# A change to a kernel

A Trainium2 kernel in Tile. Each change is traced through the code before it is run; then its result is given, and at the end why.

## The inputs

From the reference program:

~~~python
kernel_name = 'mk_seq_postln_d2_jaxref_r8_0ca6f2'
~~~

The reference program's inputs, by name, type and shape:

~~~text
L0_attn_x: float32 [8, 512, 128]
L0_attn_W_qkv: float32 [384, 128]
L0_attn_b_qkv: float32 [384]
L0_attn_W_out: float32 [128, 128]
L0_attn_b_out: float32 [128]
L0_ffn_w_gate: float32 [352, 128]
L0_ffn_w_up: float32 [352, 128]
L0_ffn_w_down: float32 [128, 352]
L1_attn_W_qkv: float32 [384, 128]
L1_attn_b_qkv: float32 [384]
L1_attn_W_proj: float32 [128, 128]
L1_attn_b_proj: float32 [128]
L1_ffn_wqkv: float32 [2, 128, 1536]
L1_ffn_q_scale: float32 [2, 64]
L1_ffn_k_scale: float32 [2, 64]
L1_ffn_wo: float32 [2, 512, 128]
L1_ffn_ln_g: float32 [2, 128]
L1_ffn_ln_b: float32 [2, 128]
L1_ffn_w1: float32 [2, 128, 682]
L1_ffn_b1: float32 [2, 682]
L1_ffn_w2: float32 [2, 341, 128]
L1_ffn_b2: float32 [2, 128]
~~~

## The kernel

This version passes the check below. Parts that the changes do not touch are left out, as marked.

~~~python
from contextlib import ExitStack
import numpy as np
import concourse.bass as bass
import concourse.tile as tile
from concourse import mybir
from concourse._compat import with_exitstack
F32 = mybir.dt.float32
F32R = mybir.dt.float32r
BF16 = mybir.dt.bfloat16
I32 = mybir.dt.int32
AF = mybir.ActivationFunctionType
ALU = mybir.AluOpType
AX = mybir.AxisListType
PSUM = bass.MemoryType.PSUM
P = 128
B, S, D = 8, 512, 128
NT = S // P
G = 4
LN_EPS = 1e-5
C_ID, C_TRI, C_SEL, C_MASK0, C_MASK, C_ROT = 0, 128, 256, 512, 640, 768
C_ALL = C_ROT + 4 * NT * 64
W_Q, W_K, W_V, W_O, W_ALL = 0, 128, 256, 384, 512
NI = 352
F_ALL = 2 * 3 * P + NI
I_CH = [(0, 128), (128, 128), (256, 96)]
HID = 341
H_CH = [(0, 128), (128, 128), (256, 85)]
HEADS, DH, INNER = 8, 64, 512
@with_exitstack
def body(ctx, tc, x, consts, rows, wa0, wa1, acols, bo, wf, wqkv, wo, w1, w2, cols, b2r, qs, ks, out):
    nc = tc.nc
    outer = ctx.enter_context(tc.tile_pool(name="outer", bufs=1))
    xn = outer.tile([P, B * NT, D], F32, name="xn")
    xs = outer.tile([P, B * NT, D], F32, name="xs")
    cst = outer.tile([P, C_ROT], F32, name="cst")
    acol = outer.tile([P, 2, 4], F32, name="acol")
    rowq = outer.tile([16, S], F32R, name="rowq")
    rowk = outer.tile([17, S], F32R, name="rowk")
    sel = outer.tile([P, 2 * P], BF16, name="sel")
    tri = outer.tile([P, P], BF16, name="tri")
    wa = [outer.tile([P, W_ALL], F32, name=f"wa{i}") for i in range(2)]
    wqkv_s = outer.tile([P, 2, 3 * INNER], F32, name="wqkv_s")
    wo_s = outer.tile([P, 2, 4, D], F32, name="wo_s")
    w1_s = outer.tile([P, 2, 2 * HID], F32, name="w1_s")
    w2_s = outer.tile([P, 2, 3, D], F32, name="w2_s")
    cols_s = outer.tile([P, 2, 8], F32, name="cols_s")
    stats = outer.tile([P, B * NT, 2], F32, name="stats")
# ... lines 48 to 52 left out
    half = outer.tile([P, NT], F32, name="half")
    nc.vector.memset(half, -0.5)
    ident = cst[:, C_ID : C_ID + P]
    nc.vector.tensor_copy(sel, cst[:, C_SEL : C_SEL + 2 * P])
    nc.vector.tensor_copy(tri, cst[:, C_TRI : C_TRI + P])
    with tc.tile_pool(name="rw", bufs=1) as once:
        raw = once.tile([17, 2, S], F32, name="raw")
# ... lines 60 to 62 left out
    held = lambda **k: tc.keep_in_program_order(nc.sync.dma_start(**k))
    def load_late():
        for b in range(1, B):
            held(out=xn[:, b * NT : (b + 1) * NT, :], in_=xv[:, b])
        held(out=cst[:, C_MASK0:C_ROT], in_=consts[:, C_MASK0:C_ROT])
        held(out=wa[1], in_=wa1)
        held(out=wqkv_s, in_=wqkv.rearrange("l p f -> p l f"))
        held(out=wo_s, in_=wo.rearrange("l (c p) d -> p l c d", p=P))
        held(out=w1_s, in_=w1.rearrange("l p f -> p l f"))
        held(out=w2_s, in_=w2.rearrange("l (c p) d -> p l c d", p=P))
        held(out=cols_s, in_=cols)
    def add_and_stats(pool, ps, base, b, c0, n):
        i0 = b * NT + c0
        nc.vector.tensor_tensor(xs[:, i0 : i0 + n, :], ps, base[:, i0 : i0 + n, :], ALU.add)
        bn = pool.tile([P, n, 6], F32, tag="bn", name="bn", bufs=2)
        for c in range(n):
            nc.vector.bn_stats(bn[:, c, :], xs[:, i0 + c, :])
        for c in range(n):
            nc.vector.bn_aggr(stats[:, i0 + c, :], bn[:, c, :])
    def layernorm(pool, b, on_act=False):
        r = pool.tile([P, NT], F32, tag="rstd", name="rstd", bufs=2)
        nc.gpsimd.tensor_scalar_add(r, stats[:, b * NT : (b + 1) * NT, 1], LN_EPS)
        nc.gpsimd.tensor_tensor(r, r, half, ALU.pow)
        if on_act:
            m = pool.tile([P, NT], F32, tag="mr", name="mr", bufs=2)
            nc.gpsimd.tensor_tensor(m, stats[:, b * NT : (b + 1) * NT, 0], r, ALU.mult)
            nc.gpsimd.tensor_scalar_mul(m, m, -1.0)
            for c in range(NT):
                i = b * NT + c
                nc.scalar.activation(xn[:, i, :], xs[:, i, :], AF.Identity, bias=m[:, c : c + 1], scale=r[:, c : c + 1])
            return
        for c in range(NT):
            i = b * NT + c
            nc.gpsimd.tensor_scalar(
                xn[:, i, :], xs[:, i, :], stats[:, i, 0:1], r[:, c : c + 1], ALU.subtract, ALU.mult
            )
    def attention(li, alibi, qs_, ks_, late=None):
        w, col = wa[li], acol[:, li]
        mm = lambda *a, **k: tc.keep_in_program_order(nc.tensor.matmul(*a, **k))
        tr = lambda *a, **k: tc.keep_in_program_order(nc.tensor.transpose(*a, **k))
        with ExitStack() as st:
            pool = lambda name, bufs, **k: st.enter_context(tc.tile_pool(name=f"{name}{li}", bufs=bufs, **k))
            const, work = pool("ac", 1), pool("aw", 2)
            dram = pool("ad", 2, space=bass.MemoryType.DRAM)
            p_s, p_t, p_av = pool("as", 3, space=PSUM), pool("at", 4, space=PSUM), pool("aav", 1, space=PSUM)
            bank = lambda name: p_t.tile([P, S], F32, tag="t", name=name)
            bvb = const.tile([P, P], F32, name="bvb")
            nc.vector.tensor_copy(bvb, col[:, 3:4].broadcast_to([P, P]))
            crow = const.tile([P, P], F32, name="crow")
            nc.scalar.dma_start(out=crow, in_=bo[li].partition_broadcast(P))
            qb = const.tile([P, 1], F32, name="qb")
            nc.vector.tensor_tensor(qb, col[:, 0:1], col[:, 1:2], ALU.mult)
            va = []
            for i in range(2):
                v = const.tile([P, NT, 16, 32], F32, name=f"va{i}")
                nc.gpsimd.memset(v, 0.0)
                nc.gpsimd.memset(v[:, :, :, 8:9], 1.0)
                va.append(v)
            def begin_x(b, h):
                ps = bank("xt_ps")
                for c in range(NT):
                    tr(ps[:, c * P : (c + 1) * P], xn[:, b * NT + c, :], ident)
                h["xT"] = work.tile([P, S], F32, tag="xT", name="xT", bufs=1)
                nc.vector.tensor_copy(h["xT"], ps)
            def begin_qk(b, h, n):
                ps = bank("qk_ps")
                mm(ps, lhsT=w[:, n * P : (n + 1) * P], rhs=h["xT"], start=True, stop=True)
                t = work.tile([P, S], F32, tag=f"x{n}", name="x", bufs=1)
                if n == 0:
                    nc.scalar.activation(t, ps, AF.Identity, bias=qb, scale=col[:, 0:1])
                else:
                    nc.scalar.activation(t, ps, AF.Identity, bias=col[:, 2:3])
                parts = work.tile([P, 2, S], F32R, tag=f"hl{n}", name="parts", bufs=1)
                hi, lo = parts[:, 0, :], parts[:, 1, :]
                nc.gpsimd.tensor_copy(hi, t)
                nc.gpsimd.tensor_tensor(lo, t, hi.bitcast(F32), ALU.subtract)
                far = dram.tile([2, 2, 64, S], F32R, tag=f"far{n}", name="far")
                for j in range(2):
                    nc.sync.dma_start(
                        out=far[j].bitcast(F32).rearrange("a c t -> c a t"), in_=parts[64 * j : 64 * j + 64].bitcast(F32)
                    )
                h["far", n] = far
            def load_qk(b, h, n, part):
                dst, pp = (qs_, ks_)[n][b % 2], slice(4 * part, 4 * part + 4)
                for j in range(2):
                    both = h["far", n][j].bitcast(F32).rearrange("a (p d) t -> a d p t", d=8)
                    for r in range(4):
                        at = 64 * j + 8 * r
                        nc.sync.dma_start(
                            out=dst[at : at + 8, pp].bitcast(F32), in_=both[r // 2 if n == 0 else r % 2][:, pp]
                        )
            def begin_v(b, h):
                h["o"] = work.tile([P, NT, P], F32, tag="o", name="o", bufs=3)
                ps = bank("v_ps").rearrange("p (c d) -> p c d", c=NT)
                for c in range(NT):
                    mm(ps[:, c, :], lhsT=h["xT"][:, c * P : (c + 1) * P], rhs=w[:, W_V : W_V + P], start=True, stop=True)
                nc.scalar.copy(va[b % 2][:, :, :, 0:8], ps.rearrange("p c (h d) -> p c h d", d=8))
            def with_bias(b):
                for c in range(NT):
                    nc.gpsimd.tensor_tensor(xs[:, b * NT + c, :], xn[:, b * NT + c, :], crow, ALU.add)
            def corrected(ps, lo, at, stop):
                for a in range(2):
                    for j in range(2):
                        r = slice(64 * j, 64 * j + 64)
                        mm(
                            ps[j][:, lo + 64 * a : lo + 64 * a + 64], lhsT=sel[r, a * P : (a + 1) * P],
                            rhs=tri[r, at : at + 64], start=False, stop=stop and a == 1, skip_group_check=True,
                        )
            def step(u, i, v, k):
                if u:
                    blk, pp = i // 2, i % 2
                    p, lo = 2 * u["g"] + pp, (i // 2) * P
                    q, kk = qs_[u["b"] % 2], ks_[u["b"] % 2]
                    ps = [p_s.tile([P, S], F32, tag="s", name="s_ps") for j in range(2)]
                    for j in range(2):
                        r = slice(64 * j, 64 * j + 63)
                        mm(
                            ps[j], lhsT=q[r, p, lo : lo + P], rhs=kk[r, p, :], start=True, stop=not alibi,
                            skip_group_check=True,
                        )
                if v:
                    vp, vlo = 2 * v["g"] + k % 2, (k // 2) * P
                    q, kk = qs_[v["b"] % 2], ks_[v["b"] % 2]
                    ts = [bank("t_ps") for j in range(2)]
                    for j in range(2):
                        r = slice(64 * j, 64 * j + 64)
                        mm(
                            ts[j], lhsT=kk[r, vp, vlo : vlo + P], rhs=q[r, vp, :], start=True, stop=not alibi,
                            skip_group_check=True,
                        )
                if u:
                    if alibi:
                        corrected(ps, lo, 0, True)
                    if i == 0:
                        u["m"] = work.tile([P, 2, 2, NT], F32, tag="m", name="m")
                    for j in range(2):
                        nc.vector.tensor_reduce(u["m"][:, j, pp, blk : blk + 1], ps[j], AX.X, ALU.max)
                if v:
                    if alibi:
                        corrected(ts, vlo, 64, True)
                    for j in range(2):
                        e = work.tile([P, S], F32, tag="e", name="e", bufs=13)
                        nc.scalar.activation(e, ts[j], AF.Exp, scale=float(SLOPES[2 * vp + j]) if alibi else 1.0)
                        v["e"].append(e)
            def shift(u):
                ps = bank("m_ps")[0:16, 0:P]
                tr(ps, u["m"].rearrange("p j a c -> p (j a c)"), ident)
                mt = work.tile([16, P], F32R, tag="mt", name="mt")
                nc.scalar.copy(mt, ps)
                q, g = qs_[u["b"] % 2], u["g"]
                for j in range(2):
                    at = 64 * j + 63
                    nc.gpsimd.dma_start(
                        out=q[at : at + 1, 2 * g : 2 * g + 2, :].bitcast(F32).rearrange("o a (c t) -> o (a c) t", t=P),
                        in_=mt[8 * j : 8 * j + 8, :].bitcast(F32),
                    )
            def values(u, blk):
                if blk == 0:
                    u["av"] = p_av.tile([P, S], F32, tag="av", name="av")
                for r in range(4):
                    mm(
                        u["av"][32 * r : 32 * r + 32, :], lhsT=va[u["b"] % 2][:, blk, 4 * u["g"] + r, :],
                        rhs=u["e"][4 * blk + r], start=(blk == 0), stop=(blk == NT - 1),
                    )
                if blk == NT - 1:
                    u["avs"] = work.tile([P, S], F32, tag="avs", name="avs")
                    nc.scalar.copy(u["avs"], u["av"])
            def divide(u):
# ... lines 231 to 233 left out
                den = work.tile([P, NT, 4], F32, tag="den", name="den")
                nc.vector.reciprocal(den, ps[:, :, :, 8])
                g = u["g"]
                nc.vector.tensor_tensor(
                    u["h"]["o"][:, :, g * 32 : (g + 1) * 32].rearrange("p c (r d) -> p c r d", d=8),
                    ps[:, :, :, 0:8],
                    den.unsqueeze(3).broadcast_to([P, NT, 4, 8]),
                    ALU.mult,
                )
                u["e"] = u["av"] = u["avs"] = None
            def end_o(h):
                ps = bank("ot_ps")
                for c in range(NT):
                    tr(ps[:, c * P : (c + 1) * P], h["o"][:, c, :], ident)
                h["oT"] = work.tile([P, S], F32, tag="oT", name="oT", bufs=1)
                nc.vector.tensor_copy(h["oT"], ps)
            def end_y(b, h):
                ps = bank("y_ps").rearrange("p (c d) -> p c d", c=NT)
                for c in range(NT):
                    mm(
                        ps[:, c, :], lhsT=h["oT"][:, c * P : (c + 1) * P], rhs=w[:, W_O : W_O + P], start=True, stop=True
                    )
                add_and_stats(work, ps, xs, b, 0, NT)
                layernorm(work, b)
            LAG, NU = 16, 2 * NT
            todo = {}
            later = lambda s, f, *a: todo.setdefault(s, []).append((f, a))
            batch, units = [{} for _ in range(B)], []
            for n in range(B * G):
                b, g = divmod(n, G)
                units.append({"b": b, "g": g, "h": batch[b], "e": []})
                s, z = n * NU, n * NU + LAG
                later(s + 9, shift, units[n])
                later(z + 12, divide, units[n])
                for blk in range(NT):
                    later(z + 2 * blk + 4, values, units[n], blk)
                if g == 0 and b + 1 < B:
                    early = max(s - 10, 1)
                    later(early, begin_x, b + 1, batch[b + 1])
                    later(early + 2, begin_qk, b + 1, batch[b + 1], 0)
                    later(early + 4, begin_qk, b + 1, batch[b + 1], 1)
                    for part in range(2):
                        for j in range(2):
                            later(s + 6 + 12 * part + 2 * j, load_qk, b + 1, batch[b + 1], j, part)
                    later(s + 20, begin_v, b + 1, batch[b + 1])
                    later(s + 20, with_bias, b + 1)
                if g == G - 1:
                    later(z + 15, end_o, batch[b])
                    later(z + 18, end_y, b, batch[b])
            begin_x(0, batch[0])
            begin_qk(0, batch[0], 0)
            begin_qk(0, batch[0], 1)
            for part in range(2):
                for j in range(2):
                    load_qk(0, batch[0], j, part)
            begin_v(0, batch[0])
            ps = bank("c_ps")[:, 0:P]
            mm(ps, lhsT=bvb, rhs=w[:, W_O : W_O + P], start=True, stop=True)
            nc.vector.tensor_tensor(crow, ps, crow, ALU.add)
            with_bias(0)
            if late:
                late()
            for s in range(B * G * NU + LAG + 20):
                n, i = divmod(s, NU)
                m, k = divmod(s - LAG, NU)
                step(units[n] if n < B * G else None, i, units[m] if 0 <= m < B * G else None, k)
                for f, a in todo.pop(s, []):
                    f(*a)
            assert not todo
    def ffn0():
        with ExitStack() as st:
            pool = lambda name, bufs, **k: st.enter_context(tc.tile_pool(name=f"f{name}", bufs=bufs, **k))
            const, work = pool("c", 1), pool("w", 2)
            p_g, p_t = pool("g", 2, space=PSUM), pool("t", 4, space=PSUM)
            def quantized(src, n, tag):
                nb = n // 16
                blocks = lambda t: t.rearrange("p (n k) -> p n k", k=16)
                over = lambda t: t.unsqueeze(2).broadcast_to([P, nb, 16])
                tile_ = lambda name, w: work.tile([P, w], F32, tag=f"{name}{tag}", name=name)
                sc, inv, y, m = tile_("sc", nb), tile_("inv", nb), tile_("y", n), tile_("m", n)
                nc.vector.tensor_reduce(sc, blocks(src), AX.X, ALU.max, apply_absolute_value=True)
                nc.vector.tensor_scalar(sc, sc, float(np.float32(1.0) / np.float32(6.0)), 1e-12, ALU.mult, ALU.max)
                nc.vector.reciprocal(inv, sc)
                nc.vector.tensor_scalar_mul(inv, inv, 1.0 - 2.0**-23)
                nc.gpsimd.tensor_tensor(blocks(y), blocks(src), over(inv), ALU.mult)
                nc.vector.tensor_single_scalar(m.bitcast(I32), y.bitcast(I32), 0x7F800000, ALU.bitwise_and)
                nc.vector.tensor_scalar(m, m, 1.0, 1.5 * 2.0**22, ALU.max, ALU.mult)
                nc.vector.tensor_tensor(y, y, m, ALU.add)
                nc.vector.tensor_tensor(y, y, m, ALU.subtract)
                nc.gpsimd.tensor_tensor(blocks(y), blocks(y), over(sc), ALU.mult)
                return y
            wgu = const.tile([P, 2, NI], F32, name="wgu")
            wd = const.tile([P, 3, D], F32, name="wd")
            wraw = const.tile([P, F_ALL], F32, name="wraw")
            nc.sync.dma_start(out=wraw, in_=wf)
            for j in range(2):
                wq = quantized(wraw[:, j * 3 * P : (j + 1) * 3 * P], 3 * P, "w")
                ps = p_t.tile([P, 3 * P], F32, tag="tr", name="w_ps")
                for c in range(3):
                    nc.tensor.transpose(ps[:, c * P : (c + 1) * P], wq[:, c * P : (c + 1) * P], ident)
                nc.scalar.copy(wgu[:, j, :], ps[:, 0:NI])
            wq = quantized(wraw[:, 6 * P : F_ALL], NI, "w")
            ps = p_t.tile([P, 3, P], F32, tag="tr", name="wd_ps")
            for c, (at, n) in enumerate(I_CH):
                nc.tensor.transpose(ps[0:n, c, :], wq[:, at : at + n], ident)
            for c, (at, n) in enumerate(I_CH):
                nc.scalar.copy(wd[0:n, c, :], ps[0:n, c, :])
            def begin(b):
                return quantized(xn[:, b * NT : (b + 1) * NT, :].rearrange("p c d -> p (c d)"), S, "x")
            def gated(b, xq):
                ps = p_t.tile([P, S], F32, tag="tr", name="xq_ps")
                for c in range(NT):
                    nc.tensor.transpose(ps[:, c * P : (c + 1) * P], xq[:, c * P : (c + 1) * P], ident)
                xqT = work.tile([P, S], F32, tag="xqT", name="xqT")
                nc.scalar.copy(xqT, ps)
                hq = []
                for half in range(2):
                    h = work.tile([P, 2, NI], F32, tag="h", name="h")
                    for t in range(2):
                        c = 2 * half + t
                        gp = p_g.tile([P, NI], F32, tag="g", name="gp")
                        up = p_g.tile([P, NI], F32, tag="u", name="up")
                        for j, ps in enumerate((gp, up)):
                            nc.tensor.matmul(
                                ps, lhsT=xqT[:, c * P : (c + 1) * P], rhs=wgu[:, j, :], start=True, stop=True
                            )
                        si = work.tile([P, NI], F32, tag="si", name="si")
                        nc.scalar.activation(si, gp, AF.Silu)
                        nc.vector.tensor_tensor(h[:, t, :], up, si, ALU.mult)
                    hq.append(quantized(h.rearrange("p t i -> p (t i)"), 2 * NI, "h"))
                return hq
            def down(b, hq):
                for half in range(2):
                    hT = work.tile([P, 3, 2, P], F32, tag="hT", name="hT")
                    for c, (at, n) in enumerate(I_CH):
                        ps = p_t.tile([P, 2, P], F32, tag="tr", name="hq_ps")
                        for t in range(2):
                            nc.tensor.transpose(ps[0:n, t, :], hq[half][:, t * NI + at : t * NI + at + n], ident)
                        nc.scalar.copy(hT[0:n, c], ps[0:n])
                    yp = p_t.tile([P, 2, D], F32, tag="tr", name="yp")
                    for t in range(2):
                        for c, (at, n) in enumerate(I_CH):
                            nc.tensor.matmul(
                                yp[:, t, :], lhsT=hT[0:n, c, t, :], rhs=wd[0:n, c, :], start=(c == 0), stop=(c == 2)
                            )
                    add_and_stats(work, yp, xn, b, 2 * half, 2)
                layernorm(work, b, on_act=True)
            xq = begin(0)
            before = None
            for b in range(B):
                hq = gated(b, xq)
                if b + 1 < B:
                    xq = begin(b + 1)
                if before:
                    down(*before)
                before = (b, hq)
            down(*before)
    def ffn1():
        mm = lambda *a, **k: tc.keep_in_program_order(nc.tensor.matmul(*a, **k))
        tr = lambda *a, **k: tc.keep_in_program_order(nc.tensor.transpose(*a, **k))
        act = lambda *a, **k: tc.keep_in_program_order(nc.scalar.activation(*a, **k))
        copy = lambda *a: tc.keep_in_program_order(nc.scalar.copy(*a))
        with ExitStack() as st:
            pool = lambda name, bufs, **k: st.enter_context(tc.tile_pool(name=f"l{name}", bufs=bufs, **k))
            const = pool("c", 1)
            p_qk, p_s, p_b = pool("q", 1, space=PSUM), pool("s", 1, space=PSUM), pool("b", 4, space=PSUM)
            bank = lambda name: p_b.tile([P, S], F32, tag="b", name=name)
            tiles = lambda t: t.rearrange("p (c d) -> p c d", c=NT)
            heads = lambda t: t.rearrange("p (h d) -> p h d", h=HEADS)
            PAD, K = 64, 2 * B
            tab = const.tile([P, 2, 2, 2, NT, DH], F32, name="tab")
            identb = const.tile([P, P], BF16, name="identb")
            nc.vector.tensor_copy(identb, ident)
            mask = const.tile([P, 2, 4, P], BF16, name="mask")
            for i, at in enumerate((C_MASK0, C_MASK)):
                nc.vector.tensor_copy(mask[:, i], cst[:, at : at + P].unsqueeze(1).broadcast_to([P, 4, P]))
            b2 = const.tile([P, 2, D], F32, name="b2")
            for l in range(2):
                nc.sync.dma_start(out=b2[:, l, :], in_=b2r[l].partition_broadcast(P))
            kTs = []
            for i in range(2):
                t = const.tile([P, 4, PAD + S], F32, name=f"kT{i}")
                nc.gpsimd.memset(t[:, :, 0:PAD], 0.0)
                kTs.append(t)
            with tc.tile_pool(name="lr", bufs=1) as once:
                rot = once.tile([P, 4, NT, DH], F32, name="rot")
                nc.sync.dma_start(out=rot.rearrange("p a c d -> p (a c d)"), in_=consts[:, C_ROT:C_ALL])
                sc = once.tile([P, 2, 2, DH], F32, name="sc")
# ... lines 422 to 447 left out
            def shifted(src, name):
                h = work.tile([P, NT, D], F32, tag=name, name=name, bufs=1)
                nc.gpsimd.memset(h[0:1, 0, 64:128], 0.0)
                for at, n in ((0, 112), (112, 15)):
                    nc.sync.dma_start(out=h[at + 1 : at + 1 + n, :, 64:128], in_=src[at : at + n, :, 64:128])
                nc.sync.dma_start(out=h[0:1, 1:NT, 64:128], in_=src[P - 1 : P, 0 : NT - 1, 64:128])
                nc.sync.dma_start(out=h[:, :, 0:64], in_=src[:, :, 0:64])
                return h
            def transposed(src, name, bufs):
                ps = bank(name)
                for c in range(NT):
                    tr(ps[:, c * P : (c + 1) * P], src[:, c, :], ident)
                t = work.tile([P, S], F32, tag=name, name=name, bufs=bufs)
                copy(t, ps)
                return t
            def rows_of(k):
                return slice((k % B) * NT, (k % B + 1) * NT)
            def proj(k, c, h):
                l = k // B
                if c == 0:
                    item[k]["ss"] = work.tile([P, NT, 2 * HEADS], F32, tag="ss", name="ss")
                ps = p_qk.tile([P, 2, INNER], F32, tag="qk", name="qk_ps")
# ... lines 470 to 474 left out
                sq = work.tile([P, 2 * INNER], F32, tag="sq", name="sq", bufs=1)
                act(sq, ps.rearrange("p n f -> p (n f)"), AF.Square)
                r = work.tile([P, 2, INNER], F32, tag="r", name="r", bufs=6)
                t2 = work.tile([P, 2, INNER], F32, tag="t2", name="t2")
# ... lines 479 to 495 left out
            def inverse_root(k):
                ss = item[k]["ss"].rearrange("p c h -> p (c h)")
                y, t = (work.tile([P, NT * 2 * HEADS], F32, tag=n, name=n) for n in ("nrm", "nt"))
                nc.vector.tensor_scalar_max(ss, ss, 1e-24)
                nc.vector.tensor_single_scalar(y.bitcast(I32), ss.bitcast(I32), 1, ALU.logical_shift_right)
                nc.vector.tensor_single_scalar(y.bitcast(I32), y.bitcast(I32), 0x7FFFFFFF, ALU.bitwise_xor)
                nc.vector.tensor_scalar_mul(y, y, 1.8352575e-20)
                for i in range(3):
                    nc.vector.scalar_tensor_tensor(t, ss, -0.5, y, ALU.mult, ALU.mult)
                    nc.vector.tensor_tensor(t, t, y, ALU.mult)
                    nc.vector.scalar_tensor_tensor(y, t, 1.5, y, ALU.add, ALU.mult)
                item[k]["nrm"] = y.rearrange("p (c n h) -> p c n h", c=NT, n=2)
            def k_norm(k, c, h):
                r = h["r"]
                nc.gpsimd.tensor_tensor(
                    heads(r[:, 1]), heads(r[:, 1]), item[k]["nrm"][:, c, 1, :].unsqueeze(2).broadcast_to([P, HEADS, DH]),
                    ALU.mult,
                )
            def operands(k, c, h):
                r = h.pop("r")
                h["qT"] = work.tile([P, 4, P], F32, tag="qT", name="qT")
                for n, dst in ((0, h["qT"]), (1, kTs[k % 2][:, :, PAD + c * P : PAD + (c + 1) * P])):
                    ps = tiles(bank("t_ps"))
                    for i in range(4):
                        tr(ps[:, i, :], r[:, n, i * P : (i + 1) * P], ident)
                    copy(dst, ps)
            def scores(k, c, h):
                kT, qT = kTs[k % 2], h.pop("qT")
                sp = [p_s.tile([P, 4, P], F32, tag=f"s{s}", name="sp") for s in range(2)]
# ... lines 525 to 535 left out
                m = work.tile([P, 2, 4], F32, tag="m", name="m")
# ... lines 537 to 541 left out
                pw = work.tile([P, 2, 4, P], F32, tag="pw", name="pw", bufs=3)
                den = work.tile([P, 2, 4], F32, tag="den", name="den")
# ... lines 544 to 555 left out
            def v_of(k, c, h):
# ... lines 557 to 561 left out
                v = work.tile([P, INNER], F32, tag="v", name="v", bufs=4)
                even = work.tile([P, INNER], F32, tag="ve", name="ve", bufs=4)
# ... lines 564 to 571 left out
            def weights_T(k, c, h):
                pw = h.pop("pw")
                h["pT"] = work.tile([P, 2, 4, P], F32, tag="pT", name="pT")
                for s in range(2):
                    ps = tiles(bank("p_ps"))
                    for pr in range(4):
                        tr(ps[:, pr, :], pw[:, s, pr, :], ident)
                    nc.vector.tensor_copy(h["pT"][:, s], ps)
            def values(k, c, h):
# ... lines 581 to 591 left out
                h["oT"] = work.tile([P, 4, P], F32, tag="oT", name="oT")
# ... lines 593 to 612 left out
            def normed(k):
                l, h = k // B, shifted(xs[:, rows_of(k), :], "hn")
                x = xs[:, rows_of(k), :]
                st_ = work.tile([P, NT, 2], F32, tag="st", name="st")
                bn = work.tile([P, NT, 6], F32, tag="bnh", name="bnh")
# ... lines 618 to 621 left out
                r = work.tile([P, NT], F32, tag="rh", name="rh")
# ... lines 623 to 632 left out
            def normed_T(k):
                item[k]["nT"] = transposed(item[k].pop("hn"), "nT", 1)
            def geglu(k):
                l, nT = k // B, item[k]["nT"]
                u = work.tile([P, 3, S], F32, tag="u", name="u", bufs=2)
                for c, (at, n) in enumerate(H_CH):
                    gp, ap = bank("gp"), bank("ap")
                    for ps, o in ((gp, HID), (ap, 0)):
                        mm(ps[0:n], lhsT=w1_s[:, l, o + at : o + at + n], rhs=nT, start=True, stop=True)
                    act(u[0:n, c, :], gp[0:n], AF.Gelu, bias=cols_s[0:n, l, 3 + c : 4 + c])
                    nc.vector.scalar_tensor_tensor(
                        u[0:n, c, :], ap[0:n], cols_s[0:n, l, c : c + 1], u[0:n, c, :], ALU.add, ALU.mult
                    )
                item[k]["u"] = u
            def finished(b):
                bn = work.tile([P, NT, 6], F32, tag="bnf", name="bnf")
                for c in range(NT):
                    nc.vector.bn_stats(bn[:, c, :], xs[:, b * NT + c, :])
                for c in range(NT):
                    nc.vector.bn_aggr(stats[:, b * NT + c, :], bn[:, c, :])
                layernorm(work, b)
                nc.sync.dma_start(out=ov[:, b], in_=xn[:, b * NT : (b + 1) * NT, :])
            ov = out.rearrange("b (c p) d -> p b c d", p=P)
            def load(k):
                item[k]["h"] = shifted((xs if k >= B else xn)[:, rows_of(k), :], "hq")
            def load_T(k):
                item[k]["hT"] = transposed(item[k].pop("h"), "hT", 3)
            LAST = NT * K
            def at_(j, f):
                if 0 <= j < LAST:
                    f(*divmod(j, NT), chunk[j])
            load(0)
            load_T(0)
            for t in range(LAST + 15):
# ... lines 667 to 672 left out
                at_(t, proj)
                if c == 1 and 0 <= k - 3 < K:
                    normed_T(k - 3)
                if c == 2 and 0 <= k - 3 < K:
                    geglu(k - 3)
                if c == 3 and k + 1 < K:
                    load_T(k + 1)
                at_(t - 5, scores)
                sums(t - 8, t - 15)
                at_(t - 7, values)
                if c == 3 and 0 <= k - 2 < K:
                    normed(k - 2)
    with tc.tile_pool(name="ops", bufs=1) as ops:
        qs_, ks_ = ([ops.tile([P, 8, S], F32R, name=f"{n}{i}") for i in range(2)] for n in "qk")
        for i in range(2):
            nc.vector.memset(qs_[i].bitcast(F32), 0.0)
            nc.gpsimd.memset(ks_[i].bitcast(F32), 0.0)
        def constant_rows(i, start):
            for j in range(2):
                for t, at, src in ((ks_[i], 63, rowk[16:17]), (qs_[i], 32, rowq), (ks_[i], 32, rowk[0:16])):
                    n = src.shape[0]
                    start(
                        out=t[64 * j + at : 64 * j + at + n].bitcast(F32),
                        in_=src.bitcast(F32).unsqueeze(1).broadcast_to([n, 8, S]),
                    )
        def first_late():
            constant_rows(1, held)
            load_late()
        constant_rows(0, nc.sync.dma_start)
        attention(0, True, qs_, ks_, first_late)
        for i in range(2):
            for j in range(2):
                nc.gpsimd.memset(ks_[i][64 * j + 32 : 64 * j + 48].bitcast(F32), 0.0)
        ffn0()
        attention(1, False, qs_, ks_)
    ffn1()
SLOPES = np.power(np.float32(2.0), np.float32(8.0) * np.arange(0, -16, -1, dtype=np.float32) / np.float32(16)).astype(
    np.float32
)
def _constants():
    p, f = np.arange(P)[:, None], np.arange(P)[None, :]
    c = np.zeros((P, C_ALL), np.float32)
    c[:, C_ID : C_ID + P] = p == f
    i = p % 64
# ... lines 717 to 722 left out
    c[:, C_MASK0 : C_MASK0 + P] = np.where(seen & ((p >= 64) | (f >= 64)), 0.0, -1e30)
    half = np.arange(0, DH, 2, dtype=np.float32)
    inv_freq = np.float32(1.0) / np.float32(10000.0) ** (half / np.float32(DH))
    t = np.arange(S, dtype=np.float32)
    freqs = (t[:, None] * inv_freq[None, :]).astype(np.float64)
    base = (half + np.float32(0.4 * DH)) / np.float32(1.4 * DH)
    power = (t - S // 2) / np.float32(32.0)
    scale = base.astype(np.float64)[None, :] ** power.astype(np.float64)[:, None]
    cos, sin = np.cos(freqs), np.sin(freqs)
    for n, sc in enumerate((8.0 * scale, 1.0 / scale)):
        for k, (a, z) in enumerate(((cos, cos), (-sin, sin))):
            tab = np.concatenate([a * sc, z * sc], 1).reshape(NT, P, DH).transpose(1, 0, 2)
            at = C_ROT + (2 * n + k) * NT * DH
            c[:, at : at + NT * DH] = tab.reshape(P, NT * DH)
    at, blk = np.arange(S) - S // 2, np.arange(S) // 64
# ... lines 738 to 744 left out
def _attention_layout(w_qkv, b_qkv, w_out):
    order = np.arange(P).reshape(8, 2, 8).transpose(1, 0, 2).reshape(-1)
    w = np.zeros((P, W_ALL), np.float32)
    w[:, W_Q : W_Q + P] = w_qkv[0:P][order].T
    w[:, W_K : W_K + P] = w_qkv[P : 2 * P][order].T
    w[:, W_V : W_V + P] = w_qkv[2 * P :].T
    w[:, W_O : W_O + P] = w_out.T
    c = np.zeros((P, 4), np.float32)
    c[:, 1], c[:, 2], c[:, 3] = b_qkv[0:P][order], b_qkv[P : 2 * P][order], b_qkv[2 * P :]
    return w, c, order // 8
def kernel(**inputs):
# ... lines 756 to 759 left out
    wa, acols = [], []
# ... lines 761 to 765 left out
    wf = np.zeros((P, F_ALL), np.float32)
    for n, name in enumerate(("L0_ffn_w_gate", "L0_ffn_w_up")):
        for c, (at, rows) in enumerate(I_CH):
# ... lines 769 to 774 left out
        for c, (at, n) in enumerate(H_CH):
# ... lines 776 to 786 left out
    args = [nc.dram_tensor(k, v.shape, mybir.dt.from_np(v.dtype), kind="ExternalInput").ap() for k, v in given.items()]
    args.append(nc.dram_tensor("out", (B, S, D), F32, kind="ExternalOutput").ap())
# ... lines 789 to 793 left out
~~~

## The check

Each version is built for the chip and then run in the instruction-level simulator with its race detector on. The run must end, and the outputs must be finite and agree with the reference within bounds. A version can fail by a data race, a semaphore race, a deadlock, NaN or inf, wrong values, a read of memory that it has not written, or a refusal by the build. The simulator fills memory that was never written with NaN and refuses most reads of bytes that still belong to an earlier tile. Tile gives a tile its slot at its first write; tiles of one tag take their slots in the order in which the code first writes them, while other ready work may be reordered; a deadlock over slots is found when the kernel is built.

## Change 1, to the kernel above

~~~diff
--- before.py
+++ after.py
@@ -96,7 +96,83 @@
             nc.gpsimd.tensor_scalar(
                 xn[:, i, :], xs[:, i, :], stats[:, i, 0:1], r[:, c : c + 1], ALU.subtract, ALU.mult
             )
-    def attention(li, alibi, qs_, ks_, late=None):
+    def quantized(src, n, y, m, dst, small):
+        nb = n // 16
+        blocks = lambda t: t.rearrange("p (n k) -> p n k", k=16)
+        over = lambda t: t.unsqueeze(2).broadcast_to([P, nb, 16])
+        sc, inv = (small.tile([P, 2 * NI // 16], F32, tag=t, name=t, bufs=n_)[:, 0:nb] for t, n_ in (("sc", 2), ("inv", 1)))
+        nc.vector.tensor_reduce(sc, blocks(src), AX.X, ALU.max, apply_absolute_value=True)
+        nc.vector.tensor_scalar(sc, sc, float(np.float32(1.0) / np.float32(6.0)), 1e-12, ALU.mult, ALU.max)
+        nc.vector.reciprocal(inv, sc)
+        nc.vector.tensor_scalar_mul(inv, inv, 1.0 - 2.0**-23)
+        nc.gpsimd.tensor_tensor(blocks(y), blocks(src), over(inv), ALU.mult)
+        nc.scalar.activation(m, y, AF.Abs)
+        nc.vector.tensor_scalar(m, m, 1.5, 2.0**22, ALU.max, ALU.mult)
+        nc.vector.tensor_tensor(y, y, m, ALU.add)
+        nc.vector.tensor_tensor(y, y, m, ALU.subtract)
+        nc.gpsimd.tensor_tensor(blocks(dst), blocks(y), over(sc), ALU.mult)
+    def tokens(b):
+        return xs[:, b * NT : (b + 1) * NT, :].rearrange("p c d -> p (c d)")
+    def quantize_tokens(b, y, m, small):
+        quantized(xn[:, b * NT : (b + 1) * NT, :].rearrange("p c d -> p (c d)"), S, y, m, tokens(b), small)
+    def quantize_weights(piece, small, bank):
+        for j in range(3):
+            n = 3 * P if j < 2 else NI
+            raw, y, m = piece(), piece(), piece()
+            nc.sync.dma_start(out=raw[:, 0:n], in_=wf[:, 3 * P * j : 3 * P * j + n])
+            quantized(raw[:, 0:n], n, y[:, 0:n], m[:, 0:n], y[:, 0:n], small)
+            ps = bank("w_ps")
+            if j < 2:
+                for c in range(3):
+                    nc.tensor.transpose(ps[:, c * P : (c + 1) * P], y[:, c * P : (c + 1) * P], ident)
+                nc.scalar.copy(wgu[:, j, :], ps[:, 0:NI])
+            else:
+                for c, (at, n) in enumerate(I_CH):
+                    nc.tensor.transpose(ps[0:n, c * P : (c + 1) * P], y[:, at : at + n], ident)
+                for c, (at, n) in enumerate(I_CH):
+                    nc.scalar.copy(wd[0:n, c, :], ps[0:n, c * P : (c + 1) * P])
+    def operand_steps(li, qs_, ks_, va, mm, tr, bank, work, dram, qb):
+        w, col = wa[li], acol[:, li]
+        def begin_x(b, h):
+            ps = bank("xt_ps")
+            for c in range(NT):
+                tr(ps[:, c * P : (c + 1) * P], xn[:, b * NT + c, :], ident)
+            h["xT"] = work.tile([P, S], F32, tag="xT", name="xT", bufs=1)
+            nc.vector.tensor_copy(h["xT"], ps)
+        def begin_qk(b, h, n):
+            ps = bank("qk_ps")
+            mm(ps, lhsT=w[:, n * P : (n + 1) * P], rhs=h["xT"], start=True, stop=True)
+            t = work.tile([P, S], F32, tag=f"x{n}", name="x", bufs=1)
+            if n == 0:
+                nc.scalar.activation(t, ps, AF.Identity, bias=qb, scale=col[:, 0:1])
+            else:
+                nc.scalar.activation(t, ps, AF.Identity, bias=col[:, 2:3])
+            parts = work.tile([P, 2, S], F32R, tag=f"hl{n}", name="parts", bufs=1)
+            hi, lo = parts[:, 0, :], parts[:, 1, :]
+            nc.gpsimd.tensor_copy(hi, t)
+            nc.gpsimd.tensor_tensor(lo, t, hi.bitcast(F32), ALU.subtract)
+            far = dram.tile([2, 2, 64, S], F32R, tag=f"far{n}", name="far")
+            for j in range(2):
+                nc.sync.dma_start(
+                    out=far[j].bitcast(F32).rearrange("a c t -> c a t"), in_=parts[64 * j : 64 * j + 64].bitcast(F32)
+                )
+            h["far", n] = far
+        def load_qk(b, h, n, part):
+            dst, pp = (qs_, ks_)[n][b % 2], slice(4 * part, 4 * part + 4)
+            for j in range(2):
+                both = h["far", n][j].bitcast(F32).rearrange("a (p d) t -> a d p t", d=8)
+                for r in range(4):
+                    at = 64 * j + 8 * r
+                    nc.sync.dma_start(
+                        out=dst[at : at + 8, pp].bitcast(F32), in_=both[r // 2 if n == 0 else r % 2][:, pp]
+                    )
+        def begin_v(b, h):
+            ps = bank("v_ps").rearrange("p (c d) -> p c d", c=NT)
+            for c in range(NT):
+                mm(ps[:, c, :], lhsT=h["xT"][:, c * P : (c + 1) * P], rhs=w[:, W_V : W_V + P], start=True, stop=True)
+            nc.scalar.copy(va[b % 2][:, :, :, 0:8], ps.rearrange("p c (h d) -> p c h d", d=8))
+        return begin_x, begin_qk, load_qk, begin_v
+    def attention(li, alibi, qs_, ks_, va, batch, late=None, tail=None):
         w, col = wa[li], acol[:, li]
         mm = lambda *a, **k: tc.keep_in_program_order(nc.tensor.matmul(*a, **k))
         tr = lambda *a, **k: tc.keep_in_program_order(nc.tensor.transpose(*a, **k))
@@ -110,53 +186,11 @@
             nc.vector.tensor_copy(bvb, col[:, 3:4].broadcast_to([P, P]))
             crow = const.tile([P, P], F32, name="crow")
             nc.scalar.dma_start(out=crow, in_=bo[li].partition_broadcast(P))
-            qb = const.tile([P, 1], F32, name="qb")
-            nc.vector.tensor_tensor(qb, col[:, 0:1], col[:, 1:2], ALU.mult)
-            va = []
-            for i in range(2):
-                v = const.tile([P, NT, 16, 32], F32, name=f"va{i}")
-                nc.gpsimd.memset(v, 0.0)
-                nc.gpsimd.memset(v[:, :, :, 8:9], 1.0)
-                va.append(v)
-            def begin_x(b, h):
-                ps = bank("xt_ps")
-                for c in range(NT):
-                    tr(ps[:, c * P : (c + 1) * P], xn[:, b * NT + c, :], ident)
-                h["xT"] = work.tile([P, S], F32, tag="xT", name="xT", bufs=1)
-                nc.vector.tensor_copy(h["xT"], ps)
-            def begin_qk(b, h, n):
-                ps = bank("qk_ps")
-                mm(ps, lhsT=w[:, n * P : (n + 1) * P], rhs=h["xT"], start=True, stop=True)
-                t = work.tile([P, S], F32, tag=f"x{n}", name="x", bufs=1)
-                if n == 0:
-                    nc.scalar.activation(t, ps, AF.Identity, bias=qb, scale=col[:, 0:1])
-                else:
-                    nc.scalar.activation(t, ps, AF.Identity, bias=col[:, 2:3])
-                parts = work.tile([P, 2, S], F32R, tag=f"hl{n}", name="parts", bufs=1)
-                hi, lo = parts[:, 0, :], parts[:, 1, :]
-                nc.gpsimd.tensor_copy(hi, t)
-                nc.gpsimd.tensor_tensor(lo, t, hi.bitcast(F32), ALU.subtract)
-                far = dram.tile([2, 2, 64, S], F32R, tag=f"far{n}", name="far")
-                for j in range(2):
-                    nc.sync.dma_start(
-                        out=far[j].bitcast(F32).rearrange("a c t -> c a t"), in_=parts[64 * j : 64 * j + 64].bitcast(F32)
-                    )
-                h["far", n] = far
-            def load_qk(b, h, n, part):
-                dst, pp = (qs_, ks_)[n][b % 2], slice(4 * part, 4 * part + 4)
-                for j in range(2):
-                    both = h["far", n][j].bitcast(F32).rearrange("a (p d) t -> a d p t", d=8)
-                    for r in range(4):
-                        at = 64 * j + 8 * r
-                        nc.sync.dma_start(
-                            out=dst[at : at + 8, pp].bitcast(F32), in_=both[r // 2 if n == 0 else r % 2][:, pp]
-                        )
-            def begin_v(b, h):
+            begin_x, begin_qk, load_qk, begin_v = operand_steps(li, qs_, ks_, va, mm, tr, bank, work, dram, qb[:, li : li + 1])
+            begun = len(batch)
+            batch += [{} for _ in range(B - begun)]
+            def hold_o(h):
                 h["o"] = work.tile([P, NT, P], F32, tag="o", name="o", bufs=3)
-                ps = bank("v_ps").rearrange("p (c d) -> p c d", c=NT)
-                for c in range(NT):
-                    mm(ps[:, c, :], lhsT=h["xT"][:, c * P : (c + 1) * P], rhs=w[:, W_V : W_V + P], start=True, stop=True)
-                nc.scalar.copy(va[b % 2][:, :, :, 0:8], ps.rearrange("p c (h d) -> p c h d", d=8))
             def with_bias(b):
                 for c in range(NT):
                     nc.gpsimd.tensor_tensor(xs[:, b * NT + c, :], xn[:, b * NT + c, :], crow, ALU.add)
@@ -258,7 +292,7 @@
             LAG, NU = 16, 2 * NT
             todo = {}
             later = lambda s, f, *a: todo.setdefault(s, []).append((f, a))
-            batch, units = [{} for _ in range(B)], []
+            units = []
             for n in range(B * G):
                 b, g = divmod(n, G)
                 units.append({"b": b, "g": g, "h": batch[b], "e": []})
@@ -267,7 +301,7 @@
                 later(z + 12, divide, units[n])
                 for blk in range(NT):
                     later(z + 2 * blk + 4, values, units[n], blk)
-                if g == 0 and b + 1 < B:
+                if g == 0 and begun <= b + 1 < B:
                     early = max(s - 10, 1)
                     later(early, begin_x, b + 1, batch[b + 1])
                     later(early + 2, begin_qk, b + 1, batch[b + 1], 0)
@@ -277,70 +311,47 @@
                             later(s + 6 + 12 * part + 2 * j, load_qk, b + 1, batch[b + 1], j, part)
                     later(s + 20, begin_v, b + 1, batch[b + 1])
                     later(s + 20, with_bias, b + 1)
+                if g == 0:
+                    later(s + 20 if b else s, hold_o, batch[b])
                 if g == G - 1:
                     later(z + 15, end_o, batch[b])
                     later(z + 18, end_y, b, batch[b])
-            begin_x(0, batch[0])
-            begin_qk(0, batch[0], 0)
-            begin_qk(0, batch[0], 1)
-            for part in range(2):
-                for j in range(2):
-                    load_qk(0, batch[0], j, part)
-            begin_v(0, batch[0])
+            if not begun:
+                begin_x(0, batch[0])
+                begin_qk(0, batch[0], 0)
+                begin_qk(0, batch[0], 1)
+                for part in range(2):
+                    for j in range(2):
+                        load_qk(0, batch[0], j, part)
+                begin_v(0, batch[0])
             ps = bank("c_ps")[:, 0:P]
             mm(ps, lhsT=bvb, rhs=w[:, W_O : W_O + P], start=True, stop=True)
             nc.vector.tensor_tensor(crow, ps, crow, ALU.add)
-            with_bias(0)
+            for b in range(max(begun, 1)):
+                with_bias(b)
             if late:
-                late()
+                late(lambda: work.tile([P, S], F32, tag="e", name="e", bufs=13), work, bank)
             for s in range(B * G * NU + LAG + 20):
                 n, i = divmod(s, NU)
                 m, k = divmod(s - LAG, NU)
                 step(units[n] if n < B * G else None, i, units[m] if 0 <= m < B * G else None, k)
                 for f, a in todo.pop(s, []):
                     f(*a)
+                if tail and s >= B * G * NU and (s - B * G * NU) % 3 == 0:
+                    t = (s - B * G * NU) // 3
+                    tail(t, work.tile([P, 2, S], F32R, tag=f"hl{t % 2}", name="parts", bufs=1).bitcast(F32), work)
             assert not todo
-    def ffn0():
+    def ffn0(qs_, ks_, va, batch):
         with ExitStack() as st:
             pool = lambda name, bufs, **k: st.enter_context(tc.tile_pool(name=f"f{name}", bufs=bufs, **k))
-            const, work = pool("c", 1), pool("w", 2)
+            work, dram = pool("w", 2), pool("d", 2, space=bass.MemoryType.DRAM)
             p_g, p_t = pool("g", 2, space=PSUM), pool("t", 4, space=PSUM)
-            def quantized(src, n, tag):
-                nb = n // 16
-                blocks = lambda t: t.rearrange("p (n k) -> p n k", k=16)
-                over = lambda t: t.unsqueeze(2).broadcast_to([P, nb, 16])
-                tile_ = lambda name, w: work.tile([P, w], F32, tag=f"{name}{tag}", name=name)
-                sc, inv, y, m = tile_("sc", nb), tile_("inv", nb), tile_("y", n), tile_("m", n)
-                nc.vector.tensor_reduce(sc, blocks(src), AX.X, ALU.max, apply_absolute_value=True)
-                nc.vector.tensor_scalar(sc, sc, float(np.float32(1.0) / np.float32(6.0)), 1e-12, ALU.mult, ALU.max)
-                nc.vector.reciprocal(inv, sc)
-                nc.vector.tensor_scalar_mul(inv, inv, 1.0 - 2.0**-23)
-                nc.gpsimd.tensor_tensor(blocks(y), blocks(src), over(inv), ALU.mult)
-                nc.vector.tensor_single_scalar(m.bitcast(I32), y.bitcast(I32), 0x7F800000, ALU.bitwise_and)
-                nc.vector.tensor_scalar(m, m, 1.0, 1.5 * 2.0**22, ALU.max, ALU.mult)
-                nc.vector.tensor_tensor(y, y, m, ALU.add)
-                nc.vector.tensor_tensor(y, y, m, ALU.subtract)
-                nc.gpsimd.tensor_tensor(blocks(y), blocks(y), over(sc), ALU.mult)
-                return y
-            wgu = const.tile([P, 2, NI], F32, name="wgu")
-            wd = const.tile([P, 3, D], F32, name="wd")
-            wraw = const.tile([P, F_ALL], F32, name="wraw")
-            nc.sync.dma_start(out=wraw, in_=wf)
-            for j in range(2):
-                wq = quantized(wraw[:, j * 3 * P : (j + 1) * 3 * P], 3 * P, "w")
-                ps = p_t.tile([P, 3 * P], F32, tag="tr", name="w_ps")
-                for c in range(3):
-                    nc.tensor.transpose(ps[:, c * P : (c + 1) * P], wq[:, c * P : (c + 1) * P], ident)
-                nc.scalar.copy(wgu[:, j, :], ps[:, 0:NI])
-            wq = quantized(wraw[:, 6 * P : F_ALL], NI, "w")
-            ps = p_t.tile([P, 3, P], F32, tag="tr", name="wd_ps")
-            for c, (at, n) in enumerate(I_CH):
-                nc.tensor.transpose(ps[0:n, c, :], wq[:, at : at + n], ident)
-            for c, (at, n) in enumerate(I_CH):
-                nc.scalar.copy(wd[0:n, c, :], ps[0:n, c, :])
-            def begin(b):
-                return quantized(xn[:, b * NT : (b + 1) * NT, :].rearrange("p c d -> p (c d)"), S, "x")
-            def gated(b, xq):
+            mm, tr = nc.tensor.matmul, nc.tensor.transpose
+            bank = lambda name: p_t.tile([P, S], F32, tag="tr", name=name)
+            begin_x, begin_qk, load_qk, begin_v = operand_steps(1, qs_, ks_, va, mm, tr, bank, work, dram, qb[:, 1:2])
+            temps = lambda n: (work.tile([P, n], F32, tag=f"{t}{n}", name=t) for t in "ym")
+            def gated(b):
+                xq = tokens(b)
                 ps = p_t.tile([P, S], F32, tag="tr", name="xq_ps")
                 for c in range(NT):
                     nc.tensor.transpose(ps[:, c * P : (c + 1) * P], xq[:, c * P : (c + 1) * P], ident)
@@ -360,7 +371,10 @@
                         si = work.tile([P, NI], F32, tag="si", name="si")
                         nc.scalar.activation(si, gp, AF.Silu)
                         nc.vector.tensor_tensor(h[:, t, :], up, si, ALU.mult)
-                    hq.append(quantized(h.rearrange("p t i -> p (t i)"), 2 * NI, "h"))
+                    h = h.rearrange("p t i -> p (t i)")
+                    y, m = temps(2 * NI)
+                    quantized(h, 2 * NI, y, m, y, work)
+                    hq.append(y)
                 return hq
             def down(b, hq):
                 for half in range(2):
@@ -378,15 +392,24 @@
                             )
                     add_and_stats(work, yp, xn, b, 2 * half, 2)
                 layernorm(work, b, on_act=True)
-            xq = begin(0)
+            y, m = temps(S)
+            quantize_tokens(B - 1, y, m, work)
             before = None
             for b in range(B):
-                hq = gated(b, xq)
-                if b + 1 < B:
-                    xq = begin(b + 1)
+                hq = gated(b)
                 if before:
                     down(*before)
                 before = (b, hq)
+                if b in (3, 5):
+                    n, h = len(batch), {}
+                    batch.append(h)
+                    begin_x(n, h)
+                    begin_qk(n, h, 0)
+                    begin_qk(n, h, 1)
+                    for part in range(2):
+                        for j in range(2):
+                            load_qk(n, h, j, part)
+                    begin_v(n, h)
             down(*before)
     def ffn1():
         mm = lambda *a, **k: tc.keep_in_program_order(nc.tensor.matmul(*a, **k))
@@ -695,16 +718,31 @@
                         out=t[64 * j + at : 64 * j + at + n].bitcast(F32),
                         in_=src.bitcast(F32).unsqueeze(1).broadcast_to([n, 8, S]),
                     )
-        def first_late():
+        va = []
+        for i in range(2):
+            v = ops.tile([P, NT, 16, 32], F32, name=f"va{i}")
+            nc.gpsimd.memset(v, 0.0)
+            nc.gpsimd.memset(v[:, :, :, 8:9], 1.0)
+            va.append(v)
+        wgu = ops.tile([P, 2, NI], F32, name="wgu")
+        wd = ops.tile([P, 3, D], F32, name="wd")
+        qb = ops.tile([P, 2], F32, name="qb")
+        nc.vector.tensor_tensor(qb, acol[:, :, 0], acol[:, :, 1], ALU.mult)
+        def first_late(piece, small, bank):
             constant_rows(1, held)
+            quantize_weights(piece, small, bank)
             load_late()
+        def first_tail(t, ym, small):
+            if t < B - 1:
+                quantize_tokens(t, ym[:, 0, :], ym[:, 1, :], small)
+        second = []
         constant_rows(0, nc.sync.dma_start)
-        attention(0, True, qs_, ks_, first_late)
+        attention(0, True, qs_, ks_, va, [], first_late, first_tail)
         for i in range(2):
             for j in range(2):
                 nc.gpsimd.memset(ks_[i][64 * j + 32 : 64 * j + 48].bitcast(F32), 0.0)
-        ffn0()
-        attention(1, False, qs_, ks_)
+        ffn0(qs_, ks_, va, second)
+        attention(1, False, qs_, ks_, va, second)
     ffn1()
 SLOPES = np.power(np.float32(2.0), np.float32(8.0) * np.arange(0, -16, -1, dtype=np.float32) / np.float32(16)).astype(
     np.float32
~~~

### Trace

1. The hunks, in order.
- `quantized` moves to `body` level. It takes `y`, `m` and `dst` from the caller and uses shared tags `sc` (2 slots) and `inv` (1 slot). `m` now comes from `AF.Abs`. New helpers: `tokens`, `quantize_tokens` (`xn` to `xs`), `quantize_weights`, `operand_steps`.
- `attention` loses `qb` and `va` and gains `begun` and `hold_o`.
- Schedule: early steps are guarded by `begun`. `late` borrows tags `e` and `t`; `tail` borrows `hl0` and `hl1`.
- `ffn0` gains a DRAM pool, tags `y512`, `m512`, `y704`, `m704`, and the operand steps at `b in (3, 5)`.
- `ops` gains `va`, `wgu`, `wd` and `qb`.

2. Does the new `m` round to the same grid? The old `m` was 1.5·2^22·2^e, which gives steps of 0.5 below 2, 1 in [2,4) and 2 in [4,8). The new one is `max(|y|, 1.5) * 2**22`.
- y = 0.7: m = 1.5·2^22, ulp 0.5, result 0.5.
- y = 1.8: m lies in [2^22, 2^23), result 2.
- y = 2.6: m lies in [2^23, 2^24), ulp 1, result 3.
- y = −5.2: ulp 2, result −6.
- The block maximum, just under 6, gives 6.

`m` is a multiple of its own ulp, so the subtraction is exact. At a binade edge, y = 2 − 2^-23 gives m = 2^23 − 0.5; the sum rounds to 2^23 + 1 and the result is 1.5 instead of 2. Only two fp32 values under 2 and two under 4 do this. An exact ratio of 2 times `1 - 2**-23` is 2 − 2^-22, where m = 2^23 − 1 and the result is 2. Among about two million values, a stray element may move one step. Exact ties may break the other way, equally rarely. The Trainium skill, ScalarE: Activation LUTs, lists abs as a filler function in every table set.

3. `quantize_weights`. j = 0, 1, 2 load columns 0:384, 384:768 and 768:1120, and `F_ALL` is 1120. The nine `piece()` tiles of tag `e` fit in 13 slots. `raw` is written by the DMA, `y` by the GpSimd multiply and `m` by `Abs`, each over `0:n` and read only there. nb = 24, 24, 22, within the 44 columns of `sc`. For j = 2 the transposes write `ps[0:128]`, `ps[0:128]` and `ps[0:96]`, and the copies read the same ranges. The `w_ps` banks follow `c_ps` in tag `t`. They depend only on the `wf` loads and the quantizing chain, which need no later `t` or `e` tile, so no cycle forms.

4. `qb` is `acol[:, :, 0] * acol[:, :, 1]`, shape [128, 2], and `qb[:, li : li + 1]` is the old product. The load of `acol` is in left-out lines, ahead of the `ops` block. `va` is set once. Attention 0 writes only columns `0:8`, so the ones in column 8 survive for layer 1.

5. Does the tail read `xn` before `end_y` writes it? `end_y(b)` is at z + 18 with n = 4b + 3, which is s = 32b + 58: 58 for b = 0, 154 for b = 3, 250 for b = 6, 282 for b = 7. The tail runs at s = 256 + 3t, t = 0..11. `if t < B - 1` limits work to t = 0..6, at s = 256..274, each after its `end_y`. Batch 7 waits for `quantize_tokens(B - 1, y, m, work)` in `ffn0`. The write to `tokens(t)` follows the `layernorm` reads of `xs` in code order, and Tile orders the two. The last `parts` of each `hl` tag was written for batch 7 at s = 184 and 186 and is freed by its DMAs. For t = 7..11 the tiles are never written, so they take no slot.

6. `xs` in `ffn0`. `gated(b)` reads `tokens(b)`. `down(b)` comes later and overwrites those rows with `add_and_stats(work, yp, xn, ...)`, whose base is `xn`. The old contents of `xs` are not needed.

7. Early operands. At b = 3, `down(0..2)` are written, and n = 0 reads `xn` batch 0. At b = 5, n = 1 fills `qs_[1]`, `ks_[1]` and `va[1]`. `load_qk` writes rows 0–31 and 64–95, apart from the memset rows 32–47 and 96–111. In `attention(1, ...)`, `begun` is 2:
- b = 0 skips, since 2 <= 1 is false.
- b = 1 begins batch 2, and b = 6 begins batch 7.
- `range(max(begun, 1))` gives `with_bias(0)` and `with_bias(1)`.

`h["xT"]` and `far` of batches 0 and 1 are last used inside `ffn0`, before their pools close.

8. `hold_o` runs at s = 0, 52, …, 244, and the first `divide` of batch b is at 32b + 28: 28, 60, …, 252. The name always exists first. `end_o` at 32b + 55 frees the tile before batch b + 1 writes at 32b + 60.

9. Slots in `ffn0`. `y704` has 2 slots, both held by `hq(b)` until the transposes of `down(b)`. The `y` write of `gated(b+1)` waits for them while holding the single `inv`. `down(b)` uses `hT`, `tr`, `bn`, `rstd` and `mr`, never `sc` or `inv`. Its `hq_ps` tiles follow `xq_ps(b+1)`, which one scalar copy frees. The inserted `xt_ps`, `qk_ps` and `v_ps` wait only on finished batches and on attention 0. PSUM holds `g` 2 + `u` 2 + `tr` 4 = 8 banks.

10. SBUF bytes per partition, small tiles rounded to 32.
- `outer`: 16384·2 + 3072 + 32 + 2048·2 + 512 + 256 + 4096 + 12288 + 4096 + 5472 + 3072 + 64 + 256 + 32 = 70112.
- `ops`: 65536 + 16384 + 2816 + 1536 + 32 = 86304. Running total 156416.
- Attention 0: constants 1024; `xT` 2048, `x0`/`x1` 4096, `hl` 8192, `o` 6144, `e` 26624, `mt` 1024, `avs` 4096, `oT` 2048 = 54272; `m` 128, `den` 128, `bn` 192, `rstd` 64, `sc` 384, `inv` 192 = 1088. Total 212800.

The Trainium skill, SBUF — State Buffer, gives about 208 KiB usable, so next to nothing remains. Three lines of `divide` and eight of the setup are left out and are not counted.

11. `ffn0` space: 8192 + 11264 (`y`, `m`) + 4096 (`xqT`) + 5632 (`h`) + 2816 (`si`) + 6144 (`hT`) + 832 (small tiles) + 14336 (`xT`, `x`, `hl`) = 53312. The total is 209728, with about 3,100 bytes spare.

12. Legality. GpSimd touches only SBUF in `quantized`. `Abs` reads and writes SBUF fp32. The tail uses the `F32R` tile through `.bitcast(F32)`, and no matmul reads it. The blocks removed from `attention` and `ffn0` carried no hand-written waits.

13. Weighing. No certain fault follows from the printed lines. The nearest risk is a build refusal for space in attention 0, which fits only barely against an approximate limit. Below it are the five unwritten tail tiles and the rare edge rounding. The riskiest new access is the tail's read of `xn` and overwrite of `xs`, closed by `if t < B - 1`, which keeps every quantized batch behind its `end_y`. The version is expected to pass, with moderate confidence.

Verdict before the run: it passes the check (chance of passing: 64 in 100).

### Result

The version passed the check. It also gave the right result on a Trainium2 chip.

## Why change 1 passed

A near version deadlocked:

~~~text
DeadlockException: Deadlock detected!
Tile sc_7586 (needed by I-7588, InstTensorReduce from kernel.py::104) is waiting for a slot of tag 'sc' (without tag= or offset=, a tile's tag is its name) of pool 'aw0' (bufs=2); all of that tag's slots are held by sc_7457, sc_7519.
Tile parts_7456 (needed by I-7464, InstActivation from kernel.py::109) is waiting for a slot of tag 'hl0' of pool 'aw0' (bufs=1); all of that tag's slots are held by parts_7455.
Tile parts_7518 (needed by I-7526, InstActivation from kernel.py::109) is waiting for a slot of tag 'hl1' of pool 'aw0' (bufs=1); all of that tag's slots are held by parts_7517.
[cut]
~~~

From that version to this one:

~~~diff
--- before.py
+++ after.py
@@ -340,5 +340,5 @@
                 if tail and s >= B * G * NU and (s - B * G * NU) % 3 == 0:
                     t = (s - B * G * NU) // 3
-                    tail(t, *(work.tile([P, 2, S], F32R, tag=f"hl{t % 2}", name="parts", bufs=1)[:, i, :].bitcast(F32) for i in range(2)), work)
+                    tail(t, work.tile([P, 2, S], F32R, tag=f"hl{t % 2}", name="parts", bufs=1).bitcast(F32), work)
             assert not todo
     def ffn0(qs_, ks_, va, batch):
@@ -733,7 +733,7 @@
             quantize_weights(piece, small, bank)
             load_late()
-        def first_tail(t, y, m, small):
+        def first_tail(t, ym, small):
             if t < B - 1:
-                quantize_tokens(t, y, m, small)
+                quantize_tokens(t, ym[:, 0, :], ym[:, 1, :], small)
         second = []
         constant_rows(0, nc.sync.dma_start)
~~~

The tightest place is the tail's scratch. `quantized` needs `y` and `m` alive together: `nc.scalar.activation(m, y, AF.Abs)` reads one and writes the other, and `y` stays live until the last GpSimd multiply into `dst`. Each `hl` tag has `bufs=1`. This version allocates one tile per `t` and splits it, `quantize_tokens(t, ym[:, 0, :], ym[:, 1, :], small)`, so one slot holds both. The tile for t = 2 waits only for t = 0 to finish.

The near version called `work.tile(...)` inside `for i in range(2)`, which made two tiles of one tag. The message shows the result: `parts_7456`, needed by the activation I-7464, waits for the `hl0` slot held by `parts_7455`. That holder is `y`, the tile made for i = 0 just before it, which cannot be released before `m` is written and read. `parts_7518` and `parts_7517` repeat this on `hl1`. `sc_7586` is a consequence: both `sc` slots, likely those of t = 0 and 1, are last read by the multiply behind the stuck `Abs`.

The rule comes from the message and the code: tiles of one tag that must be live together cannot outnumber `bufs`. In the original kernel `parts` was also one tile holding `hi` and `lo`. A deadlock found while building gives no program. This version also ran correctly on the chip.

The trace in hindsight. Step 5 carried the pass with the tail's timing (`end_y` at 32b + 58, work at s = 256..274) and the release of the `hl` slots, but it never asked whether `y` and `m` fit together in the single slot, the point the near version broke; step 13 named another access as riskiest. The sums 212800 and 209728 recount correctly. Step 4 rested on left-out lines for `acol`; step 10 on left-out lines, an assumed rounding to 32 bytes and an approximate limit. The result settles three doubts: the space fits, the five unwritten tail tiles do no harm, and the edge rounding stays within bounds on these inputs.

To carry over. When a change borrows an existing pool tag as scratch for a helper, count how many tiles of that tag the helper needs live at once and compare with `bufs`. Check whether two views come from one `tile()` call or from two.
